# Reworked hand-off of the input buffer between batch trips, and one shared semaphore for the DRAM stores

A Trainium2 kernel in raw Bass, reviewed for correctness before it was run.

## The reference

~~~python
import numpy as np
import jax
import jax.numpy as jnp
def _softmax(x, axis=-1):
    return jax.nn.softmax(x, axis=axis)
def _gelu(x):
    return jax.nn.gelu(x, approximate=True)
def _silu(x):
    return jax.nn.silu(x)
def _sigmoid(x):
    return jax.nn.sigmoid(x)
def _layernorm(x, axis=-1, eps=1e-05):
    m = jnp.mean(x, axis=axis, keepdims=True)
    v = jnp.var(x, axis=axis, keepdims=True)
    return (x - m) / jnp.sqrt(v + eps)
def _scatter_add(tgt, idx, src, axis=0):
    return tgt.at[idx].add(src)
def _segment_sum(src, seg, n):
    return jax.ops.segment_sum(src, seg, n)
kernel_name = 'mk_hybrid_d2_jaxref_r8_9fb59e'
def setup_inputs(seed: int=0):
    np.random.seed(seed)
    _w = jnp.asarray
    def _L0_attn_a_setup():
        import jax, jax.numpy as jnp
        import numpy as np
        EMBED_DIM = 128
        B, T = (4, 256)
        key = jax.random.key(seed)
        ks = jax.random.split(key, 7)
        s = 1.0 / np.sqrt(EMBED_DIM)
        return {'x': jax.random.normal(ks[0], (B, T, EMBED_DIM), dtype=jnp.float32), 'Wq': jax.random.uniform(ks[1], (EMBED_DIM, EMBED_DIM), jnp.float32, -s, s), 'bq': jax.random.uniform(ks[2], (EMBED_DIM,), jnp.float32, -s, s), 'Wk': jax.random.uniform(ks[3], (EMBED_DIM, EMBED_DIM), jnp.float32, -s, s), 'bk': jax.random.uniform(ks[4], (EMBED_DIM,), jnp.float32, -s, s), 'Wv': jax.random.uniform(ks[5], (EMBED_DIM, EMBED_DIM), jnp.float32, -s, s), 'bv': jax.random.uniform(ks[6], (EMBED_DIM,), jnp.float32, -s, s)}
    _L0_attn_a_in = _L0_attn_a_setup()
    def _L0_attn_b_setup():
        import jax, jax.numpy as jnp
        import numpy as np
        EMBED_DIM = 128
        NUM_HEADS = 16
        D_K = EMBED_DIM // NUM_HEADS
        MAX_LEN = 128
        BATCH = 4
        SEQ = 128
        key = jax.random.key(seed)
        ks = jax.random.split(key, 6)
        s = 1.0 / np.sqrt(EMBED_DIM)
        return {'x': jax.random.normal(ks[0], (BATCH, SEQ, EMBED_DIM), jnp.float32), 'Wq': jax.random.normal(ks[1], (EMBED_DIM, EMBED_DIM), jnp.float32) * s, 'bq': jnp.zeros((EMBED_DIM,), jnp.float32), 'Wk': jax.random.normal(ks[2], (EMBED_DIM, EMBED_DIM), jnp.float32) * s, 'bk': jnp.zeros((EMBED_DIM,), jnp.float32), 'Wv': jax.random.normal(ks[3], (EMBED_DIM, EMBED_DIM), jnp.float32) * s, 'bv': jnp.zeros((EMBED_DIM,), jnp.float32), 'Wo': jax.random.normal(ks[4], (EMBED_DIM, EMBED_DIM), jnp.float32) * s, 'bo': jnp.zeros((EMBED_DIM,), jnp.float32), 'rel_table': jax.random.normal(ks[5], (2 * MAX_LEN - 1, D_K), jnp.float32)}
    _L0_attn_b_in = _L0_attn_b_setup()
    def _L0_ffn_setup():
        import jax, jax.numpy as jnp
        import numpy as np
        def _bitlinear(x, w_latent):
            scale = jax.lax.stop_gradient(jnp.clip(jnp.mean(jnp.abs(w_latent), axis=1, keepdims=True), 1e-05, None))
            tern = jnp.clip(jnp.round(w_latent / scale), -1.0, 1.0)
            w = w_latent + jax.lax.stop_gradient(tern - w_latent)
            return x @ (w * scale).T
        key = jax.random.key(seed)
        ks = jax.random.split(key, 6)
        dim, hidden, rank = (128, 512, 16)
        B, S = (4, 512)
        x = jax.random.normal(ks[0], (B, S, dim), dtype=jnp.float32)
        w_fc = 0.02 * jax.random.normal(ks[1], (hidden, dim), dtype=jnp.float32)
        w_proj = 0.02 * jax.random.normal(ks[2], (dim, hidden), dtype=jnp.float32)
        u = 0.02 * jax.random.normal(ks[3], (hidden, rank), dtype=jnp.float32)
        v = 0.02 * jax.random.normal(ks[4], (rank, dim), dtype=jnp.float32)
        fast_b = jax.random.normal(ks[5], (rank, rank), dtype=jnp.float32)
        gate = jnp.float32(0.05)
        return {'x': x, 'fast_b': fast_b, 'w_fc': w_fc, 'w_proj': w_proj, 'u': u, 'v': v, 'gate': gate}
    _L0_ffn_in = _L0_ffn_setup()
    def _L1_attn_a_setup():
        import jax, jax.numpy as jnp
        import numpy as np
        EMBED = 128
        HEADS = 16
        key = jax.random.key(seed)
        ks = jax.random.split(key, 6)
        N, S = (1, 512)
        half = EMBED // 2
        x = jax.random.normal(ks[0], (N, S, EMBED), dtype=jnp.float32)
        Wq = jax.random.normal(ks[1], (half, half), dtype=jnp.float32) * 0.02
        Wk = jax.random.normal(ks[2], (half, half), dtype=jnp.float32) * 0.02
        Wv = jax.random.normal(ks[3], (half, half), dtype=jnp.float32) * 0.02
        Wo = jax.random.normal(ks[4], (EMBED, half), dtype=jnp.float32) * 0.02
        bo = jnp.zeros((EMBED,), dtype=jnp.float32)
        return {'x': x, 'Wq': Wq, 'Wk': Wk, 'Wv': Wv, 'Wo': Wo, 'bo': bo}
    _L1_attn_a_in = _L1_attn_a_setup()
    def _L1_attn_b_setup():
        import jax, jax.numpy as jnp
        import numpy as np
        B, S, E, H, W = (4, 256, 128, 16, 128)
        HD = E // H
        key = jax.random.key(seed)
        ks = jax.random.split(key, 5)
        scale = 1.0 / np.sqrt(E)
        x = jax.random.normal(ks[0], (B, S, E), dtype=jnp.float32)
        w_in = jax.random.uniform(ks[1], (3 * E, E), dtype=jnp.float32, minval=-scale, maxval=scale)
        b_in = jnp.zeros((3 * E,), dtype=jnp.float32)
        w_out = jax.random.uniform(ks[2], (E, E), dtype=jnp.float32, minval=-scale, maxval=scale)
        b_out = jnp.zeros((E,), dtype=jnp.float32)
        return {'x': x, 'w_in': w_in, 'b_in': b_in, 'w_out': w_out, 'b_out': b_out}
    _L1_attn_b_in = _L1_attn_b_setup()
    def _L1_ffn_setup():
        import jax, jax.numpy as jnp
        import numpy as np
        B, T, D, H, R, N = (16, 128, 128, 32, 64, 8)
        key = jax.random.key(seed)
        ks = jax.random.split(key, 8)
        s = lambda k, shape, fan: jax.random.normal(k, shape, jnp.float32) / np.sqrt(fan)
        return {'x': jax.random.normal(ks[0], (B, T, D), jnp.float32), 'W_base': s(ks[1], (D, D), D), 'b_base': jnp.zeros((D,), jnp.float32), 'W_enc': s(ks[2], (N, D, H), D), 'b_enc': jnp.zeros((N, H), jnp.float32), 'W_dec': s(ks[3], (N, H, D), H), 'b_dec': jnp.zeros((N, D), jnp.float32), 'W_down': s(ks[4], (N, D, R), D), 'b_down': jnp.zeros((N, R), jnp.float32), 'W_up': s(ks[5], (N, R, D), R), 'b_up': jnp.zeros((N, D), jnp.float32), 'connected_idx': jnp.arange(N, dtype=jnp.int32)}
    _L1_ffn_in = _L1_ffn_setup()
    _d = {'L0_attn_a_x': _L0_attn_a_in['x'], 'L0_attn_a_Wq': _L0_attn_a_in['Wq'], 'L0_attn_a_bq': _L0_attn_a_in['bq'], 'L0_attn_a_Wk': _L0_attn_a_in['Wk'], 'L0_attn_a_bk': _L0_attn_a_in['bk'], 'L0_attn_a_Wv': _L0_attn_a_in['Wv'], 'L0_attn_a_bv': _L0_attn_a_in['bv'], 'L0_attn_b_Wq': _L0_attn_b_in['Wq'], 'L0_attn_b_bq': _L0_attn_b_in['bq'], 'L0_attn_b_Wk': _L0_attn_b_in['Wk'], 'L0_attn_b_bk': _L0_attn_b_in['bk'], 'L0_attn_b_Wv': _L0_attn_b_in['Wv'], 'L0_attn_b_bv': _L0_attn_b_in['bv'], 'L0_attn_b_Wo': _L0_attn_b_in['Wo'], 'L0_attn_b_bo': _L0_attn_b_in['bo'], 'L0_attn_b_rel_table': _L0_attn_b_in['rel_table'], 'L0_ffn_fast_b': _L0_ffn_in['fast_b'], 'L0_ffn_w_fc': _L0_ffn_in['w_fc'], 'L0_ffn_w_proj': _L0_ffn_in['w_proj'], 'L0_ffn_u': _L0_ffn_in['u'], 'L0_ffn_v': _L0_ffn_in['v'], 'L0_ffn_gate': _L0_ffn_in['gate'], 'L1_attn_a_Wq': _L1_attn_a_in['Wq'], 'L1_attn_a_Wk': _L1_attn_a_in['Wk'], 'L1_attn_a_Wv': _L1_attn_a_in['Wv'], 'L1_attn_a_Wo': _L1_attn_a_in['Wo'], 'L1_attn_a_bo': _L1_attn_a_in['bo'], 'L1_attn_b_w_in': _L1_attn_b_in['w_in'], 'L1_attn_b_b_in': _L1_attn_b_in['b_in'], 'L1_attn_b_w_out': _L1_attn_b_in['w_out'], 'L1_attn_b_b_out': _L1_attn_b_in['b_out'], 'L1_ffn_W_base': _L1_ffn_in['W_base'], 'L1_ffn_b_base': _L1_ffn_in['b_base'], 'L1_ffn_W_enc': _L1_ffn_in['W_enc'], 'L1_ffn_b_enc': _L1_ffn_in['b_enc'], 'L1_ffn_W_dec': _L1_ffn_in['W_dec'], 'L1_ffn_b_dec': _L1_ffn_in['b_dec'], 'L1_ffn_W_down': _L1_ffn_in['W_down'], 'L1_ffn_b_down': _L1_ffn_in['b_down'], 'L1_ffn_W_up': _L1_ffn_in['W_up'], 'L1_ffn_b_up': _L1_ffn_in['b_up'], 'L1_ffn_connected_idx': _L1_ffn_in['connected_idx']}
    _x0 = _d['L0_attn_a_x']
    _d['L0_attn_a_x'] = jax.random.normal(jax.random.fold_in(jax.random.key(seed), 1), (8, 512, 128), dtype=_x0.dtype)
    del _x0
    return _d
def reference(L0_attn_a_x, L0_attn_a_Wq, L0_attn_a_bq, L0_attn_a_Wk, L0_attn_a_bk, L0_attn_a_Wv, L0_attn_a_bv, L0_attn_b_Wq, L0_attn_b_bq, L0_attn_b_Wk, L0_attn_b_bk, L0_attn_b_Wv, L0_attn_b_bv, L0_attn_b_Wo, L0_attn_b_bo, L0_attn_b_rel_table, L0_ffn_fast_b, L0_ffn_w_fc, L0_ffn_w_proj, L0_ffn_u, L0_ffn_v, L0_ffn_gate, L1_attn_a_Wq, L1_attn_a_Wk, L1_attn_a_Wv, L1_attn_a_Wo, L1_attn_a_bo, L1_attn_b_w_in, L1_attn_b_b_in, L1_attn_b_w_out, L1_attn_b_b_out, L1_ffn_W_base, L1_ffn_b_base, L1_ffn_W_enc, L1_ffn_b_enc, L1_ffn_W_dec, L1_ffn_b_dec, L1_ffn_W_down, L1_ffn_b_down, L1_ffn_W_up, L1_ffn_b_up, L1_ffn_connected_idx):
    def _L0_attn_a_ref(x, Wq, bq, Wk, bk, Wv, bv):
        import jax, jax.numpy as jnp
        import numpy as np
        EMBED_DIM = 128
        B, T = (4, 256)
        Bsz, Tlen, C = x.shape
        Q = jnp.einsum('btc,dc->btd', x, Wq) + bq
        K = jnp.einsum('btc,dc->btd', x, Wk) + bk
        V = jnp.einsum('btc,dc->btd', x, Wv) + bv
        score = jnp.einsum('bqd,bkd->bqk', Q, K) / jnp.sqrt(jnp.float32(C))
        causal = jnp.tril(jnp.ones((Tlen, Tlen), dtype=bool))
        score = jnp.where(causal, score, -jnp.inf)
        att = jax.nn.softmax(score, axis=-1)
        return jnp.einsum('bqk,bkd->bqd', att, V)
    def _L0_attn_b_ref(x, Wq, bq, Wk, bk, Wv, bv, Wo, bo, rel_table):
        import jax, jax.numpy as jnp
        import numpy as np
        EMBED_DIM = 128
        NUM_HEADS = 16
        D_K = EMBED_DIM // NUM_HEADS
        MAX_LEN = 128
        BATCH = 4
        SEQ = 128
        b, n, e = x.shape
        h, d = (NUM_HEADS, D_K)
        def proj(W, bias):
            y = jnp.einsum('bne,fe->bnf', x, W) + bias
            return y.reshape(b, n, h, d).transpose(0, 2, 1, 3)
        Q = proj(Wq, bq)
        K = proj(Wk, bk)
        V = proj(Wv, bv)
        scores_content = jnp.einsum('bhid,bhjd->bhij', Q, K)
        pos = jnp.arange(n)
        rel_pos = jnp.clip(pos[:, None] - pos[None, :] + MAX_LEN - 1, 0, 2 * MAX_LEN - 2)
        rel_emb = rel_table[rel_pos]
        scores_pos = jnp.einsum('bhid,ijd->bhij', Q, rel_emb)
        scores = (scores_content + scores_pos) / np.sqrt(d).astype(np.float32)
        attn = jax.nn.softmax(scores, axis=-1)
        out = jnp.einsum('bhij,bhjd->bhid', attn, V)
        out = out.transpose(0, 2, 1, 3).reshape(b, n, e)
        return jnp.einsum('bne,fe->bnf', out, Wo) + bo
    def _L0_ffn_ref(x, fast_b, w_fc, w_proj, u, v, gate):
        import jax, jax.numpy as jnp
        import numpy as np
        def _bitlinear(x, w_latent):
            scale = jax.lax.stop_gradient(jnp.clip(jnp.mean(jnp.abs(w_latent), axis=1, keepdims=True), 1e-05, None))
            tern = jnp.clip(jnp.round(w_latent / scale), -1.0, 1.0)
            w = w_latent + jax.lax.stop_gradient(tern - w_latent)
            return x @ (w * scale).T
        h = _bitlinear(x, w_fc) + gate * (x @ v.T @ fast_b.T @ u.T)
        r = jnp.maximum(h, 0.0)
        return _bitlinear(r * r, w_proj)
    def _L1_attn_a_ref(x, Wq, Wk, Wv, Wo, bo):
        import jax, jax.numpy as jnp
        import numpy as np
        EMBED = 128
        HEADS = 16
        N, S, E = x.shape
        H = HEADS
        Dh = E // 2 // H
        scale = float(E // H) ** 0.5
        left = x[..., :E // 2]
        q = (left @ Wq.T).reshape(N, S, H, Dh)
        k = (left @ Wk.T).reshape(N, S, H, Dh)
        v = (left @ Wv.T).reshape(N, S, H, Dh)
        energy = jnp.einsum('nqhd,nkhd->nqkh', q, k)
        att = jax.nn.softmax(energy / scale, axis=2)
        out = jnp.einsum('nqkh,nkhd->nqhd', att, v)
        out = out.reshape(N, S, E // 2)
        return out @ Wo.T + bo
    def _L1_attn_b_ref(x, w_in, b_in, w_out, b_out):
        import jax, jax.numpy as jnp
        import numpy as np
        B, S, E, H, W = (4, 256, 128, 16, 128)
        HD = E // H
        b, s, e = x.shape
        qkv = x @ w_in.T + b_in
        q, k, v = jnp.split(qkv, 3, axis=-1)
        q = q.reshape(b, s, H, HD).transpose(0, 2, 1, 3)
        k = k.reshape(b, s, H, HD).transpose(0, 2, 1, 3)
        v = v.reshape(b, s, H, HD).transpose(0, 2, 1, 3)
        scores = jnp.einsum('bhqd,bhkd->bhqk', q, k) / jnp.sqrt(jnp.asarray(HD, x.dtype))
        i = jnp.arange(s)[:, None]
        j = jnp.arange(s)[None, :]
        allowed = (j <= i) & (j >= i - W)
        scores = jnp.where(allowed[None, None], scores, jnp.asarray(-1000000000.0, x.dtype))
        attn = jax.nn.softmax(scores, axis=-1)
        out = jnp.einsum('bhqk,bhkd->bhqd', attn, v)
        out = out.transpose(0, 2, 1, 3).reshape(b, s, e)
        return out @ w_out.T + b_out
    def _L1_ffn_ref(x, W_base, b_base, W_enc, b_enc, W_dec, b_dec, W_down, b_down, W_up, b_up, connected_idx):
        import jax, jax.numpy as jnp
        import numpy as np
        B, T, D, H, R, N = (16, 128, 128, 32, 64, 8)
        base = jnp.einsum('btd,de->bte', x, W_base) + b_base
        h = jax.nn.relu(jnp.einsum('btd,ndh->nbth', x, W_enc) + b_enc[:, None, None, :])
        recon = jnp.einsum('nbth,nhd->nbtd', h, W_dec) + b_dec[:, None, None, :]
        losses = jnp.mean((recon - x[None]) ** 2, axis=(2, 3))
        top1 = jnp.argmin(losses, axis=0)
        adp = connected_idx[top1]
        Wd, bd = (W_down[adp], b_down[adp])
        Wu, bu = (W_up[adp], b_up[adp])
        mid = jax.nn.relu(jnp.einsum('btd,bdr->btr', x, Wd) + bd[:, None, :])
        adapter_out = jnp.einsum('btr,brd->btd', mid, Wu) + bu[:, None, :]
        return base + adapter_out
    x = L0_attn_a_x
    x = x + _L0_attn_a_ref(_layernorm(x, axis=-1), L0_attn_a_Wq, L0_attn_a_bq, L0_attn_a_Wk, L0_attn_a_bk, L0_attn_a_Wv, L0_attn_a_bv)
    x = x + _L0_ffn_ref(_layernorm(x, axis=-1), L0_ffn_fast_b, L0_ffn_w_fc, L0_ffn_w_proj, L0_ffn_u, L0_ffn_v, L0_ffn_gate)
    x = x + _L0_attn_b_ref(_layernorm(x, axis=-1), L0_attn_b_Wq, L0_attn_b_bq, L0_attn_b_Wk, L0_attn_b_bk, L0_attn_b_Wv, L0_attn_b_bv, L0_attn_b_Wo, L0_attn_b_bo, L0_attn_b_rel_table)
    x = x + _L0_ffn_ref(_layernorm(x, axis=-1), L0_ffn_fast_b, L0_ffn_w_fc, L0_ffn_w_proj, L0_ffn_u, L0_ffn_v, L0_ffn_gate)
    x = x + _L1_attn_a_ref(_layernorm(x, axis=-1), L1_attn_a_Wq, L1_attn_a_Wk, L1_attn_a_Wv, L1_attn_a_Wo, L1_attn_a_bo)
    x = x + _L1_ffn_ref(_layernorm(x, axis=-1), L1_ffn_W_base, L1_ffn_b_base, L1_ffn_W_enc, L1_ffn_b_enc, L1_ffn_W_dec, L1_ffn_b_dec, L1_ffn_W_down, L1_ffn_b_down, L1_ffn_W_up, L1_ffn_b_up, L1_ffn_connected_idx)
    x = x + _L1_attn_b_ref(_layernorm(x, axis=-1), L1_attn_b_w_in, L1_attn_b_b_in, L1_attn_b_w_out, L1_attn_b_b_out)
    x = x + _L1_ffn_ref(_layernorm(x, axis=-1), L1_ffn_W_base, L1_ffn_b_base, L1_ffn_W_enc, L1_ffn_b_enc, L1_ffn_W_dec, L1_ffn_b_dec, L1_ffn_W_down, L1_ffn_b_down, L1_ffn_W_up, L1_ffn_b_up, L1_ffn_connected_idx)
    return x
_drawn_inputs = setup_inputs
def setup_inputs(seed=0):
    import zlib
    import numpy as np
    out = dict(_drawn_inputs(seed))
    spreads = {'L0_attn_b_bq': (0.0, 0.449),
     'L0_attn_b_bk': (0.0, 0.8),
     'L0_attn_b_bv': (0.0, 0.1),
     'L0_attn_b_bo': (0.0, 0.1),
     'L1_attn_a_bo': (0.0, 0.1),
     'L1_attn_b_b_in': (0.0, 0.314),
     'L1_attn_b_b_out': (0.0, 0.1),
     'L1_ffn_b_base': (0.0, 0.1),
     'L1_ffn_b_enc': (0.0, 0.1),
     'L1_ffn_b_dec': (0.0, 0.1),
     'L1_ffn_b_down': (0.0, 0.1),
     'L1_ffn_b_up': (0.0, 0.1)}
    factors = {'L0_attn_a_bq': 8.0,
     'L0_attn_a_bk': 8.0,
     'L0_ffn_fast_b': 8.0,
     'L0_ffn_w_fc': 2.8,
     'L0_ffn_u': 8.0,
     'L0_ffn_v': 8.0,
     'L1_attn_a_Wq': 8.0,
     'L1_attn_a_Wk': 8.0,
     'L1_attn_a_Wv': 8.0,
     'L1_attn_a_Wo': 8.0}
    for name, (base, spread) in spreads.items():
        noise = np.random.default_rng([zlib.crc32(name.encode()), seed]).standard_normal(out[name].shape)
        drawn = base * np.exp(spread * noise) if base else spread * noise
        out[name] = jnp.asarray(drawn.astype(out[name].dtype))
    for name, factor in factors.items():
        out[name] = (out[name] * factor).astype(out[name].dtype)
    return out
~~~

## The kernel before

This version passed the check below.

Parts that the change does not touch are left out, as marked.

~~~python
from contextlib import ExitStack
import concourse.bass as bass
from concourse import mybir
ALU = mybir.AluOpType
ACT = mybir.ActivationFunctionType
AX = mybir.AxisListType
F32 = mybir.dt.float32
BF16 = mybir.dt.bfloat16
I32 = mybir.dt.int32
P = 128
B, T, E = 8, 512, 128
NT = T // P
H = 16
HG, HPG = 4, 4
IB = 64
NIB = T // IB
NU = HG * NIB
UNITS = NT + 3 * NU
MHAS = 3
DHEAD = (8, 4, 8)
POS, FULL, WINDOW = 0, 1, 2
LNS = 8
YS = 7
HID = 512
FT = HID // P
RANK = 16
NA, AH, AR = 8, 32, 64
MAXLEN = 128
NREL = 2 * MAXLEN - 1
TAPS = 4
DELTAS = (192, 128, 64, 0, -64, -128)
RTL = 512
SPLIT_ROWS = 64
SLOTS_Q = (0, 1, 2, 0, 1, 0)
SLOTS_K = (0, 0, 0, 1, 1, 2)
PREP_AT = 4096
NEG = -1e30
EPS = 1e-5
PACK = AR + E + 1
PREP_SECTIONS = (
# ... lines 41 to 43 left out
SECTIONS = (
# ... lines 45 to 51 left out
OFF = {}
WCOLS = 0
# ... lines 54 to 56 left out
PREP_COLS = 0
# ... lines 58 to 60 left out
DVE_STEPS = 337
POOL_STEPS = MHAS
def build(nc: bass.Bass, x: bass.AP, packed: bass.AP, cidx: bass.AP, out: bass.AP):
    relpad = nc.dram_tensor("relpad_scratch", (8, RTL), F32, kind="Internal").ap()
    with ExitStack() as ctx:
        def sb(name, shape, dt=F32):
            return ctx.enter_context(nc.sbuf_tensor(name, shape, dt))
        def sem(name):
            return ctx.enter_context(nc.semaphore(name))
        W = sb("W", [P, WCOLS])
# ... lines 71 to 76 left out
        masks = sb("masks", [P, 2, P], BF16)
        zero_col = sb("zero_col", [P, 1])
        cidx_i = sb("cidx_i", [P, NA], I32)
        cidx_f = sb("cidx_f", [P, NA])
# ... lines 81 to 89 left out
        X = sb("X", [P, NT, E])
        xout = sb("xout", [P, NT, E])
        stats = sb("stats", [P, NT, 6])
        mv = sb("mv", [P, NT, 2])
        fence = sb("fence", [P, 1])
        var = sb("var", [P, NT])
        hvar = sb("hvar", [P, NT])
        rs = [sb(f"rs{i}", [P, NT]) for i in range(2)]
        nt_a = sb("nt_a", [P, NT])
        nt_b = sb("nt_b", [P, NT])
        xn = sb("xn", [P, NT, E])
        xnT = sb("xnT", [E, T])
        QF = sb("QF", [P, T])
        KF = sb("KF", [P, T])
        Q3 = sb("Q3", [P, 3, T], BF16)
        K3 = sb("K3", [P, 3, T], BF16)
        VA = sb("VA", [P, NT, E + 4])
        QO = sb("QO", [SPLIT_ROWS, H, T], BF16)
        KO = sb("KO", [SPLIT_ROWS, H, T], BF16)
        WR = sb("WR", [P, 2, 16, 8])
        QH = sb("QH", [P, 2, HPG, T])
        VO = sb("VO", [P, NT, H, 32])
        PT = sb("PT", [P, 2, NT * HPG * T])
        MX = sb("MX", [P, 2, HPG * IB])
        NM = sb("NM", [P, 2, 2])
        DG = sb("DG", [P, 2, 2, P], BF16)
        OS = sb("OS", [P, T])
        Qrest = REC = xn[:, :, :].rearrange("p t e -> p (t e)")
        Krest = OS
        AT = sb("AT", [P, HG, T])
        arec = sb("arec", [P, NT])
        MID = sb("MID", [P, T])
        SEL = sb("SEL", [P, 2, PACK])
        LP = sb("LP", [P, NA])
        ch = sb("ch", [P, 8, NA])
        def pt(par):
            return PT[:, par, :].rearrange("p (t h i) -> p t h i", t=NT, h=HPG)
        relrow = PT[0:8, 0, 6144:6144 + RTL]
        PTA = PT[:, 0, 0:2 * NT * P].rearrange("p (u t i) -> p u t i", u=2, t=NT)
        RL = PT[:, 0, 0:FT * T].rearrange("p (t i) -> p t i", t=FT)
        R2 = PT[:, 1, 0:FT * T].rearrange("p (t i) -> p t i", t=FT)
        EH = PT[:, 0, 0:2 * T].rearrange("p (t i) -> p t i", t=2)
        DF = PT[:, 1, 0:2 * T].rearrange("p (t i) -> p t i", t=2)
        sq = PT[:, 1, 2 * T:4 * T].rearrange("p (t i) -> p t i", t=2)
        SB = ctx.enter_context(nc.psum_tensor("SB", [P, 3, 1024], F32))
        TB = ctx.enter_context(nc.psum_tensor("TB", [P, 512], F32))
        OB = ctx.enter_context(nc.psum_tensor("OB", [P, 512], F32))
        def bank(n):
            return SB[:, n // 2, 512 * (n % 2):512 * (n % 2) + 512]
        w_loaded = sem("w_loaded")
        prep_pe = sem("prep_pe")
        prep_dve = sem("prep_dve")
        prep_pool = sem("prep_pool")
        rel_stored = sem("rel_stored")
        rel_loaded = sem("rel_loaded")
        clip_loaded = sem("clip_loaded")
        x_loaded = sem("x_loaded")
        dve_step = sem("dve_step")
        pool_step = sem("pool_step")
        normed = sem("normed")
        turned = sem("turned")
        xnT_ready = sem("xnT_ready")
        proj_a = sem("proj_a")
        qk_a = sem("qk_a")
        v_a = sem("v_a")
        scores_ready = sem("scores_ready")
        colmax_ready = sem("colmax_ready")
        colmax_turned = sem("colmax_turned")
        shift_ready = sem("shift_ready")
        scores_shifted = sem("scores_shifted")
        probs_ready = sem("probs_ready")
        out_a = sem("out_a")
        out_a_used = sem("out_a_used")
        proj = sem("proj")
        q_high = sem("q_high")
        k_high = sem("k_high")
        q_rest = sem("q_rest")
        k_rest = sem("k_rest")
        v_ready = sem("v_ready")
        operands_in = sem("operands_in")
        wq_repeated = sem("wq_repeated")
        q_spread = sem("q_spread")
        q_hot = sem("q_hot")
        pv_ready = sem("pv_ready")
        pv_copied = sem("pv_copied")
        den_ready = sem("den_ready")
        den_used = sem("den_used")
        head_out = sem("head_out")
        hidden = sem("hidden")
        relued = sem("relued")
        squared = sem("squared")
        y_ready = sem("y_ready")
        encoded = sem("encoded")
        enc_relued = sem("enc_relued")
        decoded = sem("decoded")
        diff_ready = sem("diff_ready")
        loss_part = sem("loss_part")
        loss_ready = sem("loss_ready")
        adapter_ready = sem("adapter_ready")
        down_ready = sem("down_ready")
        mid_ready = sem("mid_ready")
        xout_ready = sem("xout_ready")
        x_stored = sem("x_stored")
        class Own:
            def __init__(self, eng, semaphore, base):
                self.eng, self.sem, self.base, self.n = eng, semaphore, base, 0
            def done(self, ins):
                self.n += 1
                ins.then_inc(self.sem, 1)
            def settle(self):
                self.eng.wait_ge(self.sem, self.base + self.n)
            def link(self, ins):
                self.done(ins)
                self.settle()
        def operands(a):
            return KO, DHEAD[a]
        def slots_of(a, ib):
            if a != WINDOW:
                return 0, NT
            return (0, 2) if ib >= 2 else (1, 2)
        N_WLOADS = 4
        OPD = 12 * 16
        ZEROED = 32
        def operands_total(a):
            return OPD * (a + 1) + (ZEROED if a >= FULL else 0)
        block = ctx.enter_context(nc.Block())
        @block.sync
        def _(sp):
            cuts = [0, OFF["onehot"][0], OFF["enc"][0], WCOLS]
            sp.dma_start(cidx_i[:, :], cidx).then_inc(w_loaded, 16)
            sp.dma_start(PT[:, 1, PREP_AT:PREP_AT + PREP_COLS], packed[:, WCOLS:]).then_inc(w_loaded, 16)
            for n in range(3):
                sp.dma_start(W[:, cuts[n]:cuts[n + 1]], packed[:, cuts[n]:cuts[n + 1]]).then_inc(w_loaded, 16)
            sp.wait_ge(prep_pool, 1)
            sp.dma_start(relpad, relrow[:, :]).then_inc(rel_stored, 16)
            sp.wait_ge(rel_stored, 16)
            for a in range(16):
                for n, dl in enumerate(DELTAS):
                    for c in range(TAPS):
                        y = 2 * MAXLEN - 1 - dl - (4 * a + c)
                        sp.dma_start(relwin[8 * a:8 * a + 8, n, c, :], relpad[:, y:y + P]).then_inc(rel_loaded, 16)
            sp.wait_ge(prep_pool, 2)
            for s, part in enumerate(SLOTS_K):
                sp.dma_start(relclip_c[8 * s:8 * s + 8, :], relparts[:, part, :]).then_inc(clip_loaded, 16)
            with sp.Fori(0, B) as b:
                sp.wait_ge(out_a_used, NT * b)
                sp.dma_start(xin[:, :, :], x[bass.ds(b, 1), :, :].rearrange("o (t p) e -> p (o t) e", p=P)
                             ).then_inc(x_loaded, 16)
                for a in range(MHAS):
                    ko, d = operands(a)
                    rows = d * H
                    def load(dst, slot, src, part):
                        sp.dma_start(dst[d * slot:d * slot + d, :, :], src[0:rows, part, :]).then_inc(operands_in, 16)
                    if a == FULL:
                        sp.wait_ge(k_high, MHAS * b + a + 1)
                        for r0 in (6 * d, 9 * d):
                            sp.dma_start(ko[r0:r0 + 3 * d, :, :], QO[48:48 + 3 * d, :, :]).then_inc(operands_in, 16)
                    for part, sq_, sk_ in ((0, q_high, k_high), (1, q_rest, k_rest), (2, q_rest, k_rest)):
                        need = MHAS * b + a + 1 if part == 0 else 2 * MHAS * b + 2 * a + part
                        sp.wait_ge(sq_, need)
                        for s in range(6):
                            if SLOTS_Q[s] == part:
                                load(QO, s, Q3, part)
                        sp.wait_ge(sk_, need)
                        for s in range(6):
                            if SLOTS_K[s] == part:
                                load(ko, s, K3, part)
                sp.wait_ge(xout_ready, b + 1)
                sp.dma_start(out[bass.ds(b, 1), :, :].rearrange("o (t p) e -> p (o t) e", p=P), xout[:, :, :]
                             ).then_inc(x_stored, 16)
            sp.wait_ge(x_stored, 16 * B)
        @block.gpsimd
        def _(pool):
            pool.memset(ones_b[:, :], 1.0)
            pool.memset(ones_f[:, :], 1.0)
            pool.memset(zero_col[:, :], 0.0)
            pool.memset(QO[:, :, :], 0.0)
            pool.memset(KO[:, :, :], 0.0)
            pool.memset(VO[:, :, :, :], 0.0)
            pool.memset(VA[:, :, :], 1.0)
            pool.memset(MID[:, :], 1.0)
            pool.memset(relclip_c[:, :], 0.0).then_inc(pool_step, 1)
            pool.wait_ge(pool_step, 1)
            pool.memset(VO[:, :, :, 8:9], 1.0)
            pool.wait_ge(w_loaded, 16 * (N_WLOADS + 1))
            rel = w("relT", 8)
            pool.tensor_copy(relrow[:, 0:MAXLEN], rel[:, 0:1].broadcast_to([8, MAXLEN]))
            pool.tensor_copy(relrow[:, MAXLEN:MAXLEN + NREL], rel)
            pool.tensor_copy(relrow[:, MAXLEN + NREL:RTL], rel[:, NREL - 1:NREL].broadcast_to([8, RTL - MAXLEN - NREL])
                             ).then_inc(prep_pool, 1)
            ends = rel[:, 0:NREL:NREL - 1]
            pool.tensor_copy(relparts[:, 0, :], ends).then_inc(pool_step, 1)
            pool.wait_ge(pool_step, 2)
            pool.tensor_tensor(relrest[:, 0, :], ends, relparts[:, 0, :], ALU.subtract).then_inc(pool_step, 1)
            pool.wait_ge(pool_step, 3)
            pool.tensor_copy(relparts[:, 1, :], relrest[:, 0, :]).then_inc(pool_step, 1)
            pool.wait_ge(pool_step, 4)
            pool.tensor_tensor(relparts[:, 2, :], relrest[:, 0, :], relparts[:, 1, :], ALU.subtract
                               ).then_inc(prep_pool, 1)
            pool.wait_ge(clip_loaded, 16 * 6)
            pool.tensor_copy(relclip[:, :, :], relclip_c[:, :].unsqueeze(2).broadcast_to([SPLIT_ROWS, 2, P])
                             ).then_inc(prep_pool, 1)
            with pool.Fori(0, B) as b:
                own = Own(pool, pool_step, b * POOL_STEPS + 4)
                for a in range(MHAS):
                    rows = DHEAD[a] * H
                    pool.wait_ge(k_high, MHAS * b + a + 1)
                    own.done(pool.tensor_tensor(Krest[0:rows, :], KF[0:rows, :], K3[0:rows, 0, :], ALU.subtract))
                    pool.tensor_tensor(K3[0:rows, 1, :], KF[0:rows, :], K3[0:rows, 0, :], ALU.subtract
                                       ).then_inc(k_rest, 1)
                    own.settle()
                    pool.wait_ge(k_rest, 2 * MHAS * b + 2 * a + 1)
                    pool.tensor_tensor(K3[0:rows, 2, :], Krest[0:rows, :], K3[0:rows, 1, :], ALU.subtract
                                       ).then_inc(k_rest, 1)
                    if a == POS:
                        for h in range(H):
                            if h >= 2:
                                pool.wait_ge(q_spread, H * b + h - 1)
                            pool.tensor_tensor(WR[:, h % 2, :, :], w("wqn0")[:, 8 * h:8 * h + 8].unsqueeze(1)
                                               .broadcast_to([P, 16, 8]), ones_f[:, :].rearrange(
                                                   "p (a d) -> p a d", a=16), ALU.mult).then_inc(wq_repeated, 1)
                assert own.n == POOL_STEPS, own.n
        @block.tensor
        def _(pe):
# ... lines 314 to 328 left out
            with pe.Fori(0, B) as b:
# ... lines 330 to 342 left out
                def single_head():
# ... lines 344 to 351 left out
                    for k in range(NT + 3):
# ... lines 353 to 369 left out
                        if k >= 3:
                            u = k - 3
                            pe.wait_ge(probs_ready, UNITS * b + u + 1)
                            if u >= 2:
                                pe.wait_ge(out_a_used, NT * b + u - 1)
                            dst = OB if u % 2 == 0 else bank(5)
                            for j in range(u + 1):
# ... lines 377 to 538 left out
        def _(act):
            act.wait_ge(w_loaded, 16 * (N_WLOADS + 1))
            with act.Fori(0, B) as b:
# ... lines 542 to 556 left out
                def multi_head(a):
                    d = DHEAD[a]
                    rows = d * H
                    first = NT + NU * a
                    bq = w(f"bq{a}") if a != FULL else zero_col[0:rows, :]
                    bk = w(f"bk{a}") if a != FULL else zero_col[0:rows, :]
                    act.wait_ge(proj, 3 * MHAS * b + 3 * a + 2)
                    act.activation(QF[0:rows, :], bank(0)[0:rows, :], ACT.Identity, bias=bq)
# ... lines 565 to 614 left out
                take_turned(6)
                multi_head(WINDOW)
                take_turned(7)
                routed_ffn(1)
        @block.vector
        def _(dve):
            dve.wait_ge(w_loaded, 16 * (N_WLOADS + 1))
            own = Own(dve, dve_step, 0)
            dve.tensor_copy(ident_b[:, :], w("ident"))
            dve.tensor_copy(masks[:, 0, :], w("keep0"))
            dve.tensor_copy(masks[:, 1, :], w("keep1"))
            own.link(dve.tensor_copy(cidx_f[:, :], cidx_i[:, :]))
            own.link(dve.tensor_scalar(wrap[:, :], cidx_f[:, :], 0.0, float(NA), ALU.is_lt, ALU.mult))
            own.link(dve.tensor_tensor(cidx_f[:, :], cidx_f[:, :], wrap[:, :], ALU.add))
            own.link(dve.tensor_scalar(cidx_f[:, :], cidx_f[:, :], 0.0, float(NA - 1), ALU.max, ALU.min))
            def ternary(src, dst, blocks, width, at):
                mag = PT[:, 0, 4096:4096 + HID].rearrange("p (t i) -> p t i", t=blocks)
                low = PT[:, 0, 4608:4608 + HID].rearrange("p (t i) -> p t i", t=blocks)
                sc_ = ch[:, 0 + at, 0:blocks]
                half = ch[:, 1 + at, 0:blocks]
                nhalf = ch[:, 2 + at, 0:blocks]
                own.link(dve.scalar_tensor_tensor(out=mag, in0=src, scalar=-1.0, in1=src, op0=ALU.mult, op1=ALU.max))
                own.link(dve.tensor_reduce(sc_, mag, AX.X, ALU.add))
                own.link(dve.tensor_scalar(sc_, sc_, 1.0 / width, EPS, ALU.mult, ALU.max))
                own.done(dve.tensor_scalar(half, sc_, 0.5, None, ALU.mult))
                own.link(dve.tensor_scalar(nhalf, sc_, -0.5, None, ALU.mult))
                for t in range(blocks):
                    own.done(dve.tensor_scalar(mag[:, t, :], src[:, t, :], half[:, t:t + 1], None, ALU.is_gt))
                    own.link(dve.tensor_scalar(low[:, t, :], src[:, t, :], nhalf[:, t:t + 1], None, ALU.is_lt))
                own.link(dve.tensor_tensor(mag, mag, low, ALU.subtract))
                own.link(dve.tensor_tensor(mag, mag, src, ALU.subtract))
                own.link(dve.tensor_tensor(mag, mag, src, ALU.add))
                for t in range(blocks):
                    ins = dve.tensor_scalar(dst[:, t, :], mag[:, t, :], sc_[:, t:t + 1], None, ALU.mult)
                    if t < blocks - 1:
                        own.done(ins)
                return ins
            ternary(w("w_fc").rearrange("p (t i) -> p t i", t=FT), RL[:, 0, :].rearrange("p (t i) -> p t i", t=FT),
                    FT, E, 0).then_inc(prep_dve, 1)
            dve.wait_ge(prep_dve, 1)
            ternary(w("w_proj").rearrange("p (t i) -> p t i", t=1), RL[:, 1, :].rearrange("p (t i) -> p t i", t=1),
                    1, HID, 3).then_inc(prep_dve, 1)
            dve.wait_ge(prep_pe, 3)
            own.done(dve.tensor_copy(Wfc[:, :], bank(0)))
            own.done(dve.tensor_copy(Wpr[:, :, :], bank(1).rearrange("p (t i) -> p t i", t=FT)))
            dve.tensor_copy(R2[0:RANK, 0, :], bank(2)[0:RANK, :]).then_inc(prep_dve, 1)
            dve.wait_ge(prep_pe, 4)
            own.settle()
            dve.scalar_tensor_tensor(out=Wfc[:, :], in0=bank(3), scalar=w("gate"), in1=Wfc[:, :], op0=ALU.mult,
                                     op1=ALU.add).then_inc(prep_dve, 1)
            prepared = own.n
            with dve.Fori(0, B) as b:
                own = Own(dve, dve_step, b * DVE_STEPS + prepared)
                def layer_norm(n, src):
                    for t in range(NT):
                        own.done(dve.bn_stats(stats[:, t, :], src[:, t, :]))
                    own.settle()
                    dve.tensor_copy(fence[:, :], zero_col[:, :])
                    for t in range(NT):
                        own.done(dve.bn_aggr(mv[:, t, :], stats[:, t, :]))
                    own.settle()
                    own.done(dve.tensor_scalar(hvar[:, :], mv[:, :, 1], EPS, 0.5, ALU.add, ALU.mult))
                    own.link(dve.tensor_scalar(var[:, :], mv[:, :, 1], EPS, None, ALU.add))
                    own.link(dve.tensor_scalar(rs[0][:, :].bitcast(I32), var[:, :].bitcast(I32), 1, None,
                                               ALU.logical_shift_right))
                    own.link(dve.tensor_scalar(rs[1][:, :].bitcast(I32), rs[0][:, :].bitcast(I32), -1.0,
                                               float(0x5F3759DF), ALU.mult, ALU.add))
                    for i in range(3):
                        old, new = rs[(i + 1) % 2], rs[i % 2]
                        own.link(dve.tensor_tensor(nt_a[:, :], old[:, :], old[:, :], ALU.mult))
                        own.link(dve.scalar_tensor_tensor(out=nt_b[:, :], in0=nt_a[:, :], scalar=-1.0, in1=hvar[:, :],
                                                          op0=ALU.mult, op1=ALU.mult))
                        own.link(dve.scalar_tensor_tensor(out=new[:, :], in0=nt_b[:, :], scalar=1.5, in1=old[:, :],
                                                          op0=ALU.add, op1=ALU.mult))
                    for t in range(NT):
                        ins = dve.tensor_scalar(xn[:, t, :], src[:, t, :], mv[:, t, 0:1], rs[0][:, t:t + 1],
                                                ALU.subtract, ALU.mult)
                        if t < NT - 1:
                            own.done(ins)
                    ins.then_inc(normed, 1)
                def add_bank(y, n, dst):
                    dve.wait_ge(y_ready, YS * b + y + 1)
                    return dve.tensor_tensor(dst[:, :, :], X[:, :, :], bank(n).rearrange("p (t e) -> p t e", t=NT), ALU.add)
                def colmax(g, k, slot_view, n, cols, single):
                    dve.wait_ge(scores_ready, UNITS * b + g + 1)
                    if single:
                        dve.tensor_copy(MX[:, k % 2, 0:cols], slot_view).then_inc(colmax_ready, 1)
                    else:
                        dve.tensor_reduce(MX[:, k % 2, 0:cols], slot_view.rearrange("p (t c) -> p c t", t=n), AX.X, ALU.max
                                          ).then_inc(colmax_ready, 1)
                def shift_rows(g, k, q):
                    dve.wait_ge(colmax_turned, UNITS * b + g + 1)
                    own.link(dve.tensor_reduce(NM[:, k % 2, 0:q], TB[:, 0:P * q].rearrange("p (q j) -> p q j", q=q),
                                               AX.X, ALU.max))
                    if g >= 2:
                        dve.wait_ge(scores_shifted, UNITS * b + g - 1)
                    dve.tensor_tensor(DG[:, k % 2, 0:q, :], w("negident").unsqueeze(1).broadcast_to([P, q, P]),
                                      NM[:, k % 2, 0:q].unsqueeze(2).broadcast_to([P, q, P]), ALU.mult
                                      ).then_inc(shift_ready, 1)
                def single_head():
                    dve.wait_ge(proj_a, 3 * b + 3)
                    dve.tensor_tensor(VA[:, :, 0:E], bank(2).rearrange("p (t e) -> p t e", t=NT),
                                      w("bv_a").unsqueeze(1).broadcast_to([P, NT, E]), ALU.add).then_inc(v_a, 1)
                    for k in range(NT + 4):
                        if k < NT:
                            colmax(k, k, SB[:, k % 3, 0:P * (k + 1)], k + 1, P, k == 0)
                        if 1 <= k <= NT:
                            shift_rows(k - 1, k - 1, 1)
                        if k >= 4:
                            u = k - 4
                            dve.wait_ge(out_a, NT * b + u + 1)
                            o = OB if u % 2 == 0 else bank(5)
                            own.link(dve.reciprocal(arec[:, u:u + 1], o[:, E:E + 1]))
                            dve.scalar_tensor_tensor(out=X[:, u, :], in0=o[:, 0:E], scalar=arec[:, u:u + 1],
                                                     in1=xin[:, u, :], op0=ALU.mult, op1=ALU.add).then_inc(out_a_used, 1)
                    dve.wait_ge(out_a_used, NT * b + NT)
                def multi_head(a):
                    d = DHEAD[a]
                    rows = d * H
                    first = NT + NU * a
                    dve.wait_ge(q_high, MHAS * b + a + 1)
                    own.done(dve.tensor_tensor(Qrest[0:rows, :], QF[0:rows, :], Q3[0:rows, 0, :], ALU.subtract))
                    dve.tensor_tensor(Q3[0:rows, 1, :], QF[0:rows, :], Q3[0:rows, 0, :], ALU.subtract
                                      ).then_inc(q_rest, 1)
                    own.settle()
                    dve.wait_ge(q_rest, 2 * MHAS * b + 2 * a + 1)
                    dve.tensor_tensor(Q3[0:rows, 2, :], Qrest[0:rows, :], Q3[0:rows, 1, :], ALU.subtract
                                      ).then_inc(q_rest, 1)
                    dve.wait_ge(proj, 3 * MHAS * b + 3 * a + 1)
                    vsrc = bank(2)[:, 0:NT * rows].rearrange("p (t h d) -> p t h d", t=NT, h=H)
                    if a == FULL:
                        dve.tensor_copy(VO[:, :, :, 0:d], vsrc).then_inc(v_ready, 1)
                    else:
                        bv = w(f"bv{a}").rearrange("p (h d) -> p h d", h=H).unsqueeze(1).broadcast_to([P, NT, H, d])
                        dve.tensor_tensor(VO[:, :, :, 0:d], vsrc, bv, ALU.add).then_inc(v_ready, 1)
                    def make_hot(h):
                        dve.wait_ge(q_spread, H * b + h + 1)
                        dve.scalar_tensor_tensor(out=QH[:, (h // HPG) % 2, h % HPG, :], in0=OB[:, :],
                                                 scalar=w("bqr0")[:, h:h + 1], in1=w("onehot"), op0=ALU.add, op1=ALU.mult
                                                 ).then_inc(q_hot, 1)
                    if a == POS:
                        for h in range(HPG):
                            make_hot(h)
                    for k in range(NU + 5):
                        hg, r = divmod(k, NIB)
                        if k < NU:
                            lo, hi = slots_of(a, r)
                            colmax(first + k, k, SB[:, k % 3, 256 * lo:256 * hi], hi - lo, HPG * IB, hi - lo == 1)
                        if 1 <= k <= NU:
                            shift_rows(first + k - 1, k - 1, 2)
                        if a == POS and r in (0, 1, 2, 6) and hg + 1 < HG:
                            make_hot(HPG * (hg + 1) + (0, 1, 2, 6).index(r))
                        if r == 4 and hg >= 1:
                            g = HG * MHAS * b + HG * a + hg
                            dve.wait_ge(den_ready, g)
                            dve.reciprocal(REC[:, :], OB[:, :]).then_inc(den_used, 1)
                            dve.wait_ge(den_used, g)
                            dve.tensor_tensor(AT[:, hg - 1, :], OS[:, :], REC[:, :], ALU.mult).then_inc(head_out, 1)
                def bit_ffn(f):
                    for t in range(FT):
                        n = FT * (2 * b + f) + t + 1
                        dve.wait_ge(relued, n)
                        dve.tensor_tensor(R2[:, t, :], RL[:, t, :], RL[:, t, :], ALU.mult).then_inc(squared, 1)
                def routed_ffn(f):
                    r = 2 * b + f
                    for n in range(NA):
                        dve.wait_ge(decoded, NA * r + n + 1)
                        if n >= 2:
                            dve.wait_ge(loss_part, NA * r + n - 1)
                        dve.scalar_tensor_tensor(out=DF[:, n % 2, :], in0=bank(2 + n % 3), scalar=w("b_dec")[:, n:n + 1],
                                                 in1=xnT[:, :], op0=ALU.add, op1=ALU.subtract).then_inc(diff_ready, 1)
                    loss, least, later, first_, hot, pick, cid, hot2 = (ch[:, i, :] for i in range(8))
                    dve.wait_ge(loss_ready, r + 1)
                    own.link(dve.tensor_copy(loss, TB[:, 0:NA]))
                    own.link(dve.tensor_reduce(least[:, 0:1], loss, AX.X, ALU.min))
                    own.link(dve.tensor_scalar(later, loss, least[:, 0:1], float(2 * NA), ALU.is_gt, ALU.mult))
                    own.link(dve.tensor_tensor(pick, later, w("iota"), ALU.add))
                    own.link(dve.tensor_reduce(first_[:, 0:1], pick, AX.X, ALU.min))
                    own.link(dve.tensor_scalar(hot, w("iota"), first_[:, 0:1], None, ALU.is_equal))
                    own.link(dve.tensor_tensor(pick, hot, cidx_f[:, :], ALU.mult))
                    own.link(dve.tensor_reduce(cid[:, 0:1], pick, AX.X, ALU.add))
                    own.link(dve.tensor_scalar(hot2, w("iota"), cid[:, 0:1], None, ALU.is_equal))
                    packs = w("pack").rearrange("p (n c) -> p n c", n=NA)
                    own.link(dve.tensor_scalar(SEL[:, 0, :], packs[:, 0, :], hot2[:, 0:1], None, ALU.mult))
                    for n in range(1, NA):
                        ins = dve.scalar_tensor_tensor(out=SEL[:, n % 2, :], in0=packs[:, n, :], scalar=hot2[:, n:n + 1],
                                                       in1=SEL[:, (n - 1) % 2, :], op0=ALU.mult, op1=ALU.add)
                        if n < NA - 1:
                            own.link(ins)
                    ins.then_inc(adapter_ready, 1)
                dve.wait_ge(x_loaded, 16 * b + 16)
                layer_norm(0, xin)
                single_head()
                layer_norm(1, X)
                bit_ffn(0)
                own.link(add_bank(0, 4, X))
                layer_norm(2, X)
                multi_head(POS)
                own.link(add_bank(1, 0, X))
                layer_norm(3, X)
                bit_ffn(1)
                own.link(add_bank(2, 4, X))
                layer_norm(4, X)
                multi_head(FULL)
                own.link(add_bank(3, 0, X))
                layer_norm(5, X)
                routed_ffn(0)
                own.link(add_bank(4, 1, X))
                layer_norm(6, X)
                multi_head(WINDOW)
                own.link(add_bank(5, 0, X))
                layer_norm(7, X)
                routed_ffn(1)
                dve.wait_ge(x_stored, 16 * b)
                add_bank(6, 1, xout).then_inc(xout_ready, 1)
                assert own.n == DVE_STEPS, own.n
def layout(i):
    import numpy as np
    f = np.float32
    s = {}
    r = np.arange(P)
    s["ident"] = np.eye(P, dtype=f)
    s["negident"] = -np.eye(P, dtype=f)
    s["keep1"] = np.where(r[:, None] <= r[None, :], 0, NEG).astype(f)
    s["keep0"] = np.where(r[:, None] >= r[None, :], 0, NEG).astype(f)
    s["onehot"] = ((np.arange(T)[None, :] // TAPS) % 16 == r[:, None] // 8).astype(f)
    s["spread"] = ((r[:, None] % 32 == 8) & (r[:, None] // 32 == r[None, :] // 32)).astype(f)
    s["iota"] = np.broadcast_to(np.arange(NA, dtype=f), (P, NA))
    rep = lambda v: np.broadcast_to(v, (P,) + v.shape[-1:])
    s["gate"] = rep(i["L0_ffn_gate"].reshape(1, 1))
    s["w_fc"] = i["L0_ffn_w_fc"].reshape(FT, P, E).transpose(1, 0, 2).reshape(P, FT * E)
    s["w_proj"] = i["L0_ffn_w_proj"]
    s["fast_b"], s["uT"], s["v"] = i["L0_ffn_fast_b"], i["L0_ffn_u"].T, i["L0_ffn_v"]
    for n in "qk":
        s[f"w{n}_a"] = i[f"L0_attn_a_W{n}"].T
        s[f"b{n}_a"] = i[f"L0_attn_a_b{n}"][:, None]
    s["wv_a"], s["bv_a"] = i["L0_attn_a_Wv"].T, rep(i["L0_attn_a_bv"])
    s["relT"] = i["L0_attn_b_rel_table"][::-1].T
    w_in, b_in = i["L1_attn_b_w_in"], i["L1_attn_b_b_in"]
    heads = (
        [i[f"L0_attn_b_W{n}"] for n in "qkv"] + [i[f"L0_attn_b_b{n}"] for n in "qkv"] + [i["L0_attn_b_Wo"], i["L0_attn_b_bo"]],
        [i[f"L1_attn_a_W{n}"] for n in "qkv"] + [None] * 3 + [i["L1_attn_a_Wo"], i["L1_attn_a_bo"]],
        [w_in[E * n:E * n + E] for n in range(3)] + [b_in[E * n:E * n + E] for n in range(3)]
        + [i["L1_attn_b_w_out"], i["L1_attn_b_b_out"]],
    )
    for a, (wq, wk, wv, bq, bk, bv, wo, bo) in enumerate(heads):
        d = DHEAD[a]
        for n, m in (("q", wq), ("k", wk)):
            s[f"w{n}{a}"] = m.reshape(H, d, -1).transpose(2, 1, 0).reshape(-1, d * H)
        s[f"wv{a}"] = wv.T
        if bq is not None:
            for n, m in (("q", bq), ("k", bk)):
                s[f"b{n}{a}"] = m.reshape(H, d).T.reshape(-1, 1)
            s[f"bv{a}"] = rep(bv)
        padded = np.zeros((HPG, 32, HG, E), f)
        padded[:, 0:d] = wo.T.reshape(HG, HPG, d, E).transpose(1, 2, 0, 3)
        padded[0, 8, 0] = bo
        s[f"wo{a}"] = padded.reshape(P, HG * E)
    s["wqn0"] = heads[0][0].T
    s["bqr0"] = np.tile(heads[0][3].reshape(H, 8).T, (16, 1))
    s["enc"] = i["L1_ffn_W_enc"].transpose(1, 0, 2).reshape(E, NA * AH)
    s["b_enc"] = i["L1_ffn_b_enc"].reshape(2, P).T
    dec = np.zeros((P, NA, E), f)
    for n in range(NA):
        dec[AH * (n % 4):AH * (n % 4) + AH, n] = i["L1_ffn_W_dec"][n]
# ... lines 880 to 894 left out
def kernel(**inputs):
# ... lines 896 to 905 left out
    args = [nc.dram_tensor(n, a.shape, mybir.dt.from_np(a.dtype), kind="ExternalInput").ap() for n, a in arrays.items()]
    args.append(nc.dram_tensor("out_dram", (B, T, E), F32, kind="ExternalOutput").ap())
# ... lines 908 to 911 left out
~~~

## The change

The input load gets a credit semaphore of its own, `xin_free`. VectorE grants one credit before the batch loop and one after each single-head stage, when `xin` has been read for the last time, and the sync engine waits for credit `b + 1` before it loads trip `b`. The scratch store of the relative table and the output stores now share one semaphore, `stored`, whose first 16 belong to the scratch store. The number of semaphores stays the same, and each credit rides on a one-column copy from `zero_col` into `fence`.

~~~diff
--- before.py
+++ after.py
@@ -139,12 +139,12 @@
         w_loaded = sem("w_loaded")
         prep_pe = sem("prep_pe")
         prep_dve = sem("prep_dve")
         prep_pool = sem("prep_pool")
-        rel_stored = sem("rel_stored")
         rel_loaded = sem("rel_loaded")
         clip_loaded = sem("clip_loaded")
         x_loaded = sem("x_loaded")
+        xin_free = sem("xin_free")
         dve_step = sem("dve_step")
         pool_step = sem("pool_step")
         normed = sem("normed")
         turned = sem("turned")
@@ -188,9 +188,9 @@
         adapter_ready = sem("adapter_ready")
         down_ready = sem("down_ready")
         mid_ready = sem("mid_ready")
         xout_ready = sem("xout_ready")
-        x_stored = sem("x_stored")
+        stored = sem("stored")
         class Own:
             def __init__(self, eng, semaphore, base):
                 self.eng, self.sem, self.base, self.n = eng, semaphore, base, 0
             def done(self, ins):
@@ -220,10 +220,10 @@
             sp.dma_start(PT[:, 1, PREP_AT:PREP_AT + PREP_COLS], packed[:, WCOLS:]).then_inc(w_loaded, 16)
             for n in range(3):
                 sp.dma_start(W[:, cuts[n]:cuts[n + 1]], packed[:, cuts[n]:cuts[n + 1]]).then_inc(w_loaded, 16)
             sp.wait_ge(prep_pool, 1)
-            sp.dma_start(relpad, relrow[:, :]).then_inc(rel_stored, 16)
-            sp.wait_ge(rel_stored, 16)
+            sp.dma_start(relpad, relrow[:, :]).then_inc(stored, 16)
+            sp.wait_ge(stored, 16)
             for a in range(16):
                 for n, dl in enumerate(DELTAS):
                     for c in range(TAPS):
                         y = 2 * MAXLEN - 1 - dl - (4 * a + c)
@@ -231,9 +231,9 @@
             sp.wait_ge(prep_pool, 2)
             for s, part in enumerate(SLOTS_K):
                 sp.dma_start(relclip_c[8 * s:8 * s + 8, :], relparts[:, part, :]).then_inc(clip_loaded, 16)
             with sp.Fori(0, B) as b:
-                sp.wait_ge(out_a_used, NT * b)
+                sp.wait_ge(xin_free, b + 1)
                 sp.dma_start(xin[:, :, :], x[bass.ds(b, 1), :, :].rearrange("o (t p) e -> p (o t) e", p=P)
                              ).then_inc(x_loaded, 16)
                 for a in range(MHAS):
                     ko, d = operands(a)
@@ -255,10 +255,10 @@
                             if SLOTS_K[s] == part:
                                 load(ko, s, K3, part)
                 sp.wait_ge(xout_ready, b + 1)
                 sp.dma_start(out[bass.ds(b, 1), :, :].rearrange("o (t p) e -> p (o t) e", p=P), xout[:, :, :]
-                             ).then_inc(x_stored, 16)
-            sp.wait_ge(x_stored, 16 * B)
+                             ).then_inc(stored, 16)
+            sp.wait_ge(stored, 16 * B + 16)
         @block.gpsimd
         def _(pool):
             pool.memset(ones_b[:, :], 1.0)
             pool.memset(ones_f[:, :], 1.0)
@@ -662,8 +662,9 @@
             own.settle()
             dve.scalar_tensor_tensor(out=Wfc[:, :], in0=bank(3), scalar=w("gate"), in1=Wfc[:, :], op0=ALU.mult,
                                      op1=ALU.add).then_inc(prep_dve, 1)
             prepared = own.n
+            dve.tensor_copy(fence[:, :], zero_col[:, :]).then_inc(xin_free, 1)
             with dve.Fori(0, B) as b:
                 own = Own(dve, dve_step, b * DVE_STEPS + prepared)
                 def layer_norm(n, src):
                     for t in range(NT):
@@ -727,8 +728,9 @@
                             own.link(dve.reciprocal(arec[:, u:u + 1], o[:, E:E + 1]))
                             dve.scalar_tensor_tensor(out=X[:, u, :], in0=o[:, 0:E], scalar=arec[:, u:u + 1],
                                                      in1=xin[:, u, :], op0=ALU.mult, op1=ALU.add).then_inc(out_a_used, 1)
                     dve.wait_ge(out_a_used, NT * b + NT)
+                    dve.tensor_copy(fence[:, :], zero_col[:, :]).then_inc(xin_free, 1)
                 def multi_head(a):
                     d = DHEAD[a]
                     rows = d * H
                     first = NT + NU * a
@@ -824,9 +826,9 @@
                 multi_head(WINDOW)
                 own.link(add_bank(5, 0, X))
                 layer_norm(7, X)
                 routed_ffn(1)
-                dve.wait_ge(x_stored, 16 * b)
+                dve.wait_ge(stored, 16 * b + 16)
                 add_bank(6, 1, xout).then_inc(xout_ready, 1)
                 assert own.n == DVE_STEPS, own.n
 def layout(i):
     import numpy as np
~~~

## The check

The check is the build for the chip, then a run in the instruction-level simulator with its race detector on. The run must end, and the outputs must be finite and agree with the reference within bounds. The ways it can end:

A. it passes
B. a data race: two accesses to the same memory (SBUF, PSUM or DRAM) that nothing orders, a PSUM bank conflict among them
C. a semaphore race: a wait that different increments can meet, or an increment or clear that is not ordered with a wait and can change what the wait sees
D. deadlock or hang: instructions wait on each other for ever, whether the build finds the cycle, the simulator stops, or the run times out
E. NaN or inf turns up in an output or on the way
F. wrong values: finite, but they differ from the reference by more than the check allows
G. a read of memory that was never written or still holds another tile's data, or an access out of bounds
H. the build refuses the kernel: no space, an operand or instruction that the hardware rules do not allow, or a check of the builder such as low-precision accumulation
I. the chip stops the program with an error

## The review, before the run

**`stored` counts.** The relpad store brings it to 16, and SP waits for 16 before going on. Trip `b` of VectorE waits for `16 * b + 16`, which is the relpad store plus outputs 0 to b-1. Output `b` is issued only after `xout_ready >= b + 1`, and that increment follows VectorE's wait. So at most one DMA on this semaphore is in flight, and no later store can fill in for an earlier one. The final value is 16 + 8*16 = 144, which equals `16 * B + 16`. Safe.

**`xin_free` counts.** One credit precedes the loop and one follows each `single_head`. SP needs 1 on trip 0 and `b + 1` on trip `b`. Credit `b + 2` can arrive only after VectorE has used load `b`, so the waits cannot be met by a later increment. The last value is 9 and nobody needs it. Safe.

**Reuse of `xin`.** The layer norm reads it, and the last readers are the four `scalar_tensor_tensor` ops that increment `out_a_used`. VectorE waits for `NT * b + NT` before the new copy, so the credit follows every read. Safe.

**Deadlock.** SP now waits for VectorE's preparation before the first x load. That preparation visibly needs only `w_loaded`, `prep_pe` and its own semaphores. SP has issued the weight, relwin and clip loads before it reaches the new wait. No cycle is visible.

**`fence` write after write.** Between any two copies into `fence` there are VectorE ops with increments and an `own.settle()`, for example the four `bn_stats`. Safe. Nothing reads `fence`, so numerics do not change. The new copies do not go through `own`, so `DVE_STEPS` still holds.

**`zero_col`, read by the copy before the loop.** GpSimd writes it with `pool.memset(zero_col[:, :], 0.0)`. That memset has no increment of its own. It is published through the later `pool_step` and `prep_pool` increments.

Until now VectorE read `zero_col` only in `layer_norm`, after `dve.wait_ge(x_loaded, 16 * b + 16)`. SP issues that load after `sp.wait_ge(prep_pool, 1)` and `sp.wait_ge(prep_pool, 2)`. The chain memset, `prep_pool`, SP, `x_loaded`, VectorE therefore ordered the read.

The new `dve.tensor_copy(fence[:, :], zero_col[:, :]).then_inc(xin_free, 1)` stands before the loop, ahead of any `x_loaded` wait. It cannot borrow that chain, because the first x load now waits for this very copy.

Before it, VectorE has waited only for these:
- `w_loaded >= 80`: five SP DMAs issued with no wait on GpSimd.
- `prep_dve` and `dve_step`: its own increments.
- `prep_pe` 3 and 4: TensorE's preparation.

VectorE never waits on `prep_pool` or `pool_step`. The only way left is through TensorE, if its hidden preparation waits for GpSimd, directly or through another engine, before its third or fourth increment. That work appears to consume the ternary weights, `fast_b`, `uT`, `v` and the identity. All of these come from DMA or VectorE, so it has no data reason to wait for GpSimd. A wait for `relclip` most naturally comes after it or in the POS scores.

The Trainium skill's "Trainium Architecture — The Big Picture" says engines run independently and synchronise only through semaphores. In simulated time the small memset is third in GpSimd's stream and surely lands long before the copy. The value should be 0.0, with no NaN or unwritten read. A race detector that goes by semaphore order would still report the pair. The copy inside `single_head` is safe, because it follows `x_loaded`.

**Least trusted place:** the pre-loop copy's read of `zero_col`. It is clean only if the hidden TensorE preparation waits for GpSimd.

A 0.29, B 0.63, C 0.03, D 0.02, E 0.003, F 0.007, G 0.01, H 0.007, I 0.003

Forecast: B

## The result

The version failed with a data race.

~~~text
RaceCondition: Single-core race (core 0)
READ(zero_col) without proper synchronization with prior op WRITE(zero_col) which is Pool instruction #7, but this READ is only synchronized with Pool instructions through #4.
Prior Instruction I-552 :  PL Memset out=[dt.float32@zero_col_set:[[1, 128], [1, 1]]] mode=Const constant=0 
Current Instruction I-4858 : DVE TensorCopy out=[dt.float32@fence_set:[[1, 128], [1, 1]]] in=[dt.float32@zero_col_set:[[1, 128], [1, 1]]]  update:S[xin_free]++1
~~~

## The repair

A later version passed the same check. Against the failing version:

~~~diff
--- before.py
+++ after.py
@@ -657,26 +657,26 @@
             dve.wait_ge(prep_pe, 3)
             own.done(dve.tensor_copy(Wfc[:, :], bank(0)))
             own.done(dve.tensor_copy(Wpr[:, :, :], bank(1).rearrange("p (t i) -> p t i", t=FT)))
             dve.tensor_copy(R2[0:RANK, 0, :], bank(2)[0:RANK, :]).then_inc(prep_dve, 1)
             dve.wait_ge(prep_pe, 4)
             own.settle()
             dve.scalar_tensor_tensor(out=Wfc[:, :], in0=bank(3), scalar=w("gate"), in1=Wfc[:, :], op0=ALU.mult,
                                      op1=ALU.add).then_inc(prep_dve, 1)
             prepared = own.n
-            dve.tensor_copy(fence[:, :], zero_col[:, :]).then_inc(xin_free, 1)
+            dve.tensor_copy(fence[:, :], w("ident")[:, 0:1]).then_inc(xin_free, 1)
             with dve.Fori(0, B) as b:
                 own = Own(dve, dve_step, b * DVE_STEPS + prepared)
                 def layer_norm(n, src):
                     for t in range(NT):
                         own.done(dve.bn_stats(stats[:, t, :], src[:, t, :]))
                     own.settle()
-                    dve.tensor_copy(fence[:, :], zero_col[:, :])
+                    dve.tensor_copy(fence[:, :], w("ident")[:, 0:1])
                     for t in range(NT):
                         own.done(dve.bn_aggr(mv[:, t, :], stats[:, t, :]))
                     own.settle()
                     own.done(dve.tensor_scalar(hvar[:, :], mv[:, :, 1], EPS, 0.5, ALU.add, ALU.mult))
                     own.link(dve.tensor_scalar(var[:, :], mv[:, :, 1], EPS, None, ALU.add))
                     own.link(dve.tensor_scalar(rs[0][:, :].bitcast(I32), var[:, :].bitcast(I32), 1, None,
                                                ALU.logical_shift_right))
                     own.link(dve.tensor_scalar(rs[1][:, :].bitcast(I32), rs[0][:, :].bitcast(I32), -1.0,
                                                float(0x5F3759DF), ALU.mult, ALU.add))
@@ -723,19 +723,19 @@
                             shift_rows(k - 1, k - 1, 1)
                         if k >= 4:
                             u = k - 4
                             dve.wait_ge(out_a, NT * b + u + 1)
                             o = OB if u % 2 == 0 else bank(5)
                             own.link(dve.reciprocal(arec[:, u:u + 1], o[:, E:E + 1]))
                             dve.scalar_tensor_tensor(out=X[:, u, :], in0=o[:, 0:E], scalar=arec[:, u:u + 1],
                                                      in1=xin[:, u, :], op0=ALU.mult, op1=ALU.add).then_inc(out_a_used, 1)
                     dve.wait_ge(out_a_used, NT * b + NT)
-                    dve.tensor_copy(fence[:, :], zero_col[:, :]).then_inc(xin_free, 1)
+                    dve.tensor_copy(fence[:, :], w("ident")[:, 0:1]).then_inc(xin_free, 1)
                 def multi_head(a):
                     d = DHEAD[a]
                     rows = d * H
                     first = NT + NU * a
                     dve.wait_ge(q_high, MHAS * b + a + 1)
                     own.done(dve.tensor_tensor(Qrest[0:rows, :], QF[0:rows, :], Q3[0:rows, 0, :], ALU.subtract))
                     dve.tensor_tensor(Q3[0:rows, 1, :], QF[0:rows, :], Q3[0:rows, 0, :], ALU.subtract
                                       ).then_inc(q_rest, 1)
                     own.settle()
~~~

## Which parts matter

Each of these was run through the same check:

- only the part of the repair at lines 666 to 666 (from `dve.tensor_copy(fence[:, :], zero_col[:, :]).then_inc(xin_free, 1)`) of the failing version: passed the check
- only the part of the repair at lines 673 to 673 (from `dve.tensor_copy(fence[:, :], zero_col[:, :])`) of the failing version: failed with a data race, as before
- only the part of the repair at lines 732 to 732 (from `dve.tensor_copy(fence[:, :], zero_col[:, :]).then_inc(xin_free, 1)`) of the failing version: failed with a data race, as before

## Why

The fault is the copy that grants the first credit, placed before VectorE's batch loop: `dve.tensor_copy(fence[:, :], zero_col[:, :]).then_inc(xin_free, 1)`. It reads `zero_col`, which GpSimd fills with `pool.memset(zero_col[:, :], 0.0)`. No wait that VectorE has passed by then covers that memset.

VectorE has waited there for `w_loaded`, its own `dve_step` and `prep_dve`, and `prep_pe`. The five loads behind `w_loaded` are issued by the sync engine with no wait on GpSimd. The TensorE preparation behind `prep_pe` is left out of the listing. The message settles that it brings no order with the memset: the write is "Pool instruction #7", and the read is "only synchronized with Pool instructions through #4".

In the earlier version `layer_norm` read the same column and passed. That read comes after `dve.wait_ge(x_loaded, 16 * b + 16)`, and the sync engine issues that load after `sp.wait_ge(prep_pool, 1)` and `sp.wait_ge(prep_pool, 2)`. The order thus came through GpSimd's `prep_pool`, the sync engine and the load. The new copy stands ahead of any `x_loaded` wait. It cannot use that path, because the first load now waits for `xin_free` 1, which this copy itself gives.

The reported instruction carries `update:S[xin_free]++1`. That rules out the copy in `layer_norm` and leaves the two credit copies. The runs of parts choose between them: changing line 666 alone passed, while changing only line 673 or only line 732 failed as before.

Line 666 now reads `w("ident")[:, 0:1]`. The sync engine's DMAs write it, and VectorE opens with a wait on `w_loaded` for 16 * 5 = 80, the full count of the five loads. VectorE already copied `w("ident")` into `ident_b` after that same wait. This is a cure: the unordered access is gone, and the new source is covered by a wait already passed. The copied value does not matter, since no line shown reads `fence`; the copy only carries the increment.

Lines 673 and 732 are not needed. Their copies follow an `x_loaded` wait and stay ordered even with `zero_col` as the source, as the pass with line 666 alone shows. They only make the three copies alike.

The rest of the change, namely `stored` and the `b + 1` credits, went through the passing run unaltered. The evidence does not show what TensorE's preparation waits for, only that it does not help here. A `dve.wait_ge(prep_pool, 1)` before the copy should also order the read; not run.

## On a chip

Probably only the checker objects: the copied value goes into `fence`, which no line shown reads, and the `xin_free` increment does not depend on that value, so a read that came before the memset would change nothing. This rests on the code; no chip run is shown.

## The review in hindsight

The forecast was right, and it named the right line and cause. The deciding step was to ask how VectorE's older reads of `zero_col` had been ordered, to find the chain "memset, `prep_pool`, SP, `x_loaded`, VectorE", and to see that the new copy stands before it and "cannot borrow that chain". It then listed every wait VectorE had passed and found none that reaches GpSimd in the code shown.

The one open point was TensorE's preparation, which is left out of the listing. The review marked its verdict as depending on it, and the tool's "only synchronized with Pool instructions through #4" closes it. Its finding that the copy inside `single_head` is safe is borne out by the pass with line 666 alone. How long before the copy the memset lands in simulated time was not shown by any run; the message shows only that it came first, since it names the memset as the prior instruction.

## What to carry to other kernels

When an instruction is copied to an earlier place, list its operands again and find for each the wait that orders its writer at the new place. A constant set once by another engine is no exception: its earlier readers may have been covered only by a chain through a load that the new line precedes. If the instruction exists only to carry an increment, give it a source that a wait already passed on that engine covers, as `w("ident")` after `w_loaded` did here.
